# Reordered weight loading, weight folding and the first two context tiles in the prologue, across the sync, scalar, vector and tensor engines

A Trainium2 kernel in raw Bass, reviewed for correctness before it was run.

## The reference

~~~python
import numpy as np
import jax
import jax.numpy as jnp
def _softmax(x, axis=-1):
    return jax.nn.softmax(x, axis=axis)
def _gelu(x):
    return jax.nn.gelu(x, approximate=True)
def _silu(x):
    return jax.nn.silu(x)
def _sigmoid(x):
    return jax.nn.sigmoid(x)
def _layernorm(x, axis=-1, eps=1e-05):
    m = jnp.mean(x, axis=axis, keepdims=True)
    v = jnp.var(x, axis=axis, keepdims=True)
    return (x - m) / jnp.sqrt(v + eps)
def _scatter_add(tgt, idx, src, axis=0):
    return tgt.at[idx].add(src)
def _segment_sum(src, seg, n):
    return jax.ops.segment_sum(src, seg, n)
kernel_name = 'mk_pixart_resid_d1_seqx_r4_dd5409'
def setup_inputs(seed: int=0):
    np.random.seed(seed)
    _w = jnp.asarray
    def _rec_inputs():
        import jax
        import jax.numpy as jnp
        _rk = jax.random.key(seed)
        x = -0.003379 + 0.9984 * jax.random.normal(jax.random.fold_in(_rk, 1), (8, 256, 256), jnp.float32)
        _lenS = 256 - jax.random.randint(jax.random.fold_in(_rk, 7), (8,), 0, max(1, 256 // 4) + 1, jnp.int32)
        _lenS2 = 256 - jax.random.randint(jax.random.fold_in(_rk, 8), (8,), 0, max(1, 256 // 4) + 1, jnp.int32)
        cond_1024 = -0.0142567 + 1.00875 * jax.random.normal(jax.random.fold_in(_rk, 11), (8, 256), jnp.float32)
        _ctx_1024P = jax.random.normal(jax.random.fold_in(_rk, 12), (8, 16, 256), jnp.float32)
        _ctx_1024c = jax.random.dirichlet(jax.random.fold_in(_rk, 512), 0.3 * jnp.ones((16,), jnp.float32), (8, 256))
        _ctx_1024t = jnp.einsum('bsk,bkd->bsd', _ctx_1024c, _ctx_1024P)
        _ctx_1024t = _ctx_1024t * jax.lax.rsqrt(jnp.mean(jnp.square(_ctx_1024t)) + 1e-12) * 0.953939
        ctx_1024 = -5.72187e-05 + 0.999849 * (_ctx_1024t + 0.3 * jax.random.normal(jax.random.fold_in(_rk, 612), (8, 256, 256), jnp.float32))
        return (x, cond_1024, ctx_1024)
    x, cond_1024, ctx_1024 = _rec_inputs()
    def _L0_xcond_setup():
        import jax, jax.numpy as jnp
        import numpy as np
        B, N, K, D, T = (16, 1024, 16, 256, 3)
        EPS_ATTN = 1e-08
        LN_EPS = 1e-05
        def _ln(x, g, b):
            mu = jnp.mean(x, axis=-1, keepdims=True)
            var = jnp.mean(jnp.square(x - mu), axis=-1, keepdims=True)
            return (x - mu) * jax.lax.rsqrt(var + LN_EPS) * g + b
        key = jax.random.key(seed)
        ks = jax.random.split(key, 16)
        w = lambda k, i, o: jax.random.normal(k, (i, o), jnp.float32) * 0.02
        inp = {'x_cls': jax.random.normal(ks[0], (B, D), jnp.float32), 'x': jax.random.normal(ks[1], (B, N, D), jnp.float32), 'noise': jax.random.normal(ks[2], (B, K, D), jnp.float32), 'q_mu': jax.random.normal(ks[3], (1, 1, D), jnp.float32), 'q_logsig': jax.random.normal(ks[4], (1, 1, D), jnp.float32) * 0.02, 'lnkv_g': jnp.ones((D,), jnp.float32), 'lnkv_b': jnp.zeros((D,), jnp.float32), 'lnq_g': jnp.ones((D,), jnp.float32), 'lnq_b': jnp.zeros((D,), jnp.float32), 'lnm_g': jnp.ones((D,), jnp.float32), 'lnm_b': jnp.zeros((D,), jnp.float32), 'lnp_g': jnp.ones((D,), jnp.float32), 'lnp_b': jnp.zeros((D,), jnp.float32), 'wk': w(ks[5], D, D), 'bk': jnp.zeros((D,), jnp.float32), 'wv': w(ks[6], D, D), 'bv': jnp.zeros((D,), jnp.float32), 'wq': w(ks[7], D, D), 'bq': jnp.zeros((D,), jnp.float32), 'wu': w(ks[8], D, D), 'bu': jnp.zeros((D,), jnp.float32), 'w1': w(ks[9], D, D), 'b1': jnp.zeros((D,), jnp.float32), 'w2': w(ks[10], D, D), 'b2': jnp.zeros((D,), jnp.float32)}
        return inp
    _L0_xcond_all = _L0_xcond_setup()
    _L0_xcond_in = {k: v for k, v in _L0_xcond_all.items() if k in ('q_mu', 'q_logsig', 'lnkv_g', 'lnkv_b', 'lnq_g', 'lnq_b', 'lnm_g', 'lnm_b', 'lnp_g', 'lnp_b', 'wk', 'bk', 'wv', 'bv', 'wq', 'bq', 'wu', 'bu', 'w1', 'b1', 'w2', 'b2')}
    del _L0_xcond_all
    def _L0_ffn_setup():
        import jax, jax.numpy as jnp
        import numpy as np
        EPS = 1e-06
        LN_EPS = 1e-05
        def _absmean_core(W):
            gamma = jnp.mean(jnp.abs(W)) + EPS
            Ws = W / gamma
            Wq = jnp.sign(Ws) * jnp.minimum(jnp.round(jnp.abs(Ws)), 1.0)
            return (Wq, gamma)
        @jax.custom_vjp
        def absmean(W):
            return _absmean_core(W)[0]
        def _absmean_fwd(W):
            Wq, gamma = _absmean_core(W)
            return (Wq, gamma)
        def _absmean_bwd(gamma, g):
            return (g / gamma,)
        absmean.defvjp(_absmean_fwd, _absmean_bwd)
        def layernorm(x, w, b, eps=LN_EPS):
            mu = jnp.mean(x, axis=-1, keepdims=True)
            var = jnp.mean((x - mu) ** 2, axis=-1, keepdims=True)
            return (x - mu) * jax.lax.rsqrt(var + eps) * w + b
        key = jax.random.key(seed)
        k1, k2, k3 = jax.random.split(key, 3)
        d, h = (256, 1024)
        B, T = (8, 512)
        return {'x': jax.random.normal(k1, (B, T, d), jnp.float32), 'W_fc': jax.random.normal(k2, (h, d), jnp.float32), 'ln_w': jnp.ones((h,), jnp.float32), 'ln_b': jnp.zeros((h,), jnp.float32), 'W_proj': jax.random.normal(k3, (d, h), jnp.float32)}
    _L0_ffn_all = _L0_ffn_setup()
    _L0_ffn_in = {k: v for k, v in _L0_ffn_all.items() if k in ('W_fc', 'ln_w', 'ln_b', 'W_proj')}
    del _L0_ffn_all
    return {'x': x, 'cond_1024': cond_1024, 'ctx_1024': ctx_1024, 'L0_xcond_q_mu': _L0_xcond_in['q_mu'], 'L0_xcond_q_logsig': _L0_xcond_in['q_logsig'], 'L0_xcond_lnkv_g': _L0_xcond_in['lnkv_g'], 'L0_xcond_lnkv_b': _L0_xcond_in['lnkv_b'], 'L0_xcond_lnq_g': _L0_xcond_in['lnq_g'], 'L0_xcond_lnq_b': _L0_xcond_in['lnq_b'], 'L0_xcond_lnm_g': _L0_xcond_in['lnm_g'], 'L0_xcond_lnm_b': _L0_xcond_in['lnm_b'], 'L0_xcond_lnp_g': _L0_xcond_in['lnp_g'], 'L0_xcond_lnp_b': _L0_xcond_in['lnp_b'], 'L0_xcond_wk': _L0_xcond_in['wk'], 'L0_xcond_bk': _L0_xcond_in['bk'], 'L0_xcond_wv': _L0_xcond_in['wv'], 'L0_xcond_bv': _L0_xcond_in['bv'], 'L0_xcond_wq': _L0_xcond_in['wq'], 'L0_xcond_bq': _L0_xcond_in['bq'], 'L0_xcond_wu': _L0_xcond_in['wu'], 'L0_xcond_bu': _L0_xcond_in['bu'], 'L0_xcond_w1': _L0_xcond_in['w1'], 'L0_xcond_b1': _L0_xcond_in['b1'], 'L0_xcond_w2': _L0_xcond_in['w2'], 'L0_xcond_b2': _L0_xcond_in['b2'], 'L0_ffn_W_fc': _L0_ffn_in['W_fc'], 'L0_ffn_ln_w': _L0_ffn_in['ln_w'], 'L0_ffn_ln_b': _L0_ffn_in['ln_b'], 'L0_ffn_W_proj': _L0_ffn_in['W_proj']}
def reference(x, cond_1024, ctx_1024, L0_xcond_q_mu, L0_xcond_q_logsig, L0_xcond_lnkv_g, L0_xcond_lnkv_b, L0_xcond_lnq_g, L0_xcond_lnq_b, L0_xcond_lnm_g, L0_xcond_lnm_b, L0_xcond_lnp_g, L0_xcond_lnp_b, L0_xcond_wk, L0_xcond_bk, L0_xcond_wv, L0_xcond_bv, L0_xcond_wq, L0_xcond_bq, L0_xcond_wu, L0_xcond_bu, L0_xcond_w1, L0_xcond_b1, L0_xcond_w2, L0_xcond_b2, L0_ffn_W_fc, L0_ffn_ln_w, L0_ffn_ln_b, L0_ffn_W_proj):
    import jax
    import jax.numpy as jnp
    def _L0_xcond_ref(x_cls, x, noise, q_mu, q_logsig, lnkv_g, lnkv_b, lnq_g, lnq_b, lnm_g, lnm_b, lnp_g, lnp_b, wk, bk, wv, bv, wq, bq, wu, bu, w1, b1, w2, b2):
        import jax, jax.numpy as jnp
        import numpy as np
        B, N, K, D, T = (16, 1024, 16, 256, 3)
        EPS_ATTN = 1e-08
        LN_EPS = 1e-05
        def _ln(x, g, b):
            mu = jnp.mean(x, axis=-1, keepdims=True)
            var = jnp.mean(jnp.square(x - mu), axis=-1, keepdims=True)
            return (x - mu) * jax.lax.rsqrt(var + LN_EPS) * g + b
        scale = D ** (-0.5)
        x_in = _ln(x, lnkv_g, lnkv_b)
        k = x_in @ wk + bk
        v = x_in @ wv + bv
        slots = q_mu + jnp.exp(q_logsig) * noise
        for _ in range(T):
            prev = slots
            q = _ln(slots, lnq_g, lnq_b) @ wq + bq
            logits = jnp.einsum('bnd,bkd->bnk', k, q) / scale
            attn = jax.nn.softmax(logits, axis=-1) + EPS_ATTN
            attn = attn / jnp.sum(attn, axis=1, keepdims=True)
            upd = jnp.einsum('bnk,bnd->bkd', attn, v)
            slots = upd @ wu + bu + prev
            h = _ln(slots, lnm_g, lnm_b) @ w1 + b1
            slots = jax.nn.gelu(h, approximate=False) @ w2 + b2 + slots
            slots = _ln(slots + x_cls[:, None, :], lnp_g, lnp_b)
        return slots
    def _L0_ffn_ref(x, W_fc, ln_w, ln_b, W_proj):
        import jax, jax.numpy as jnp
        import numpy as np
        EPS = 1e-06
        LN_EPS = 1e-05
        def _absmean_core(W):
            gamma = jnp.mean(jnp.abs(W)) + EPS
            Ws = W / gamma
            Wq = jnp.sign(Ws) * jnp.minimum(jnp.round(jnp.abs(Ws)), 1.0)
            return (Wq, gamma)
        @jax.custom_vjp
        def absmean(W):
            return _absmean_core(W)[0]
        def _absmean_fwd(W):
            Wq, gamma = _absmean_core(W)
            return (Wq, gamma)
        def _absmean_bwd(gamma, g):
            return (g / gamma,)
        absmean.defvjp(_absmean_fwd, _absmean_bwd)
        def layernorm(x, w, b, eps=LN_EPS):
            mu = jnp.mean(x, axis=-1, keepdims=True)
            var = jnp.mean((x - mu) ** 2, axis=-1, keepdims=True)
            return (x - mu) * jax.lax.rsqrt(var + eps) * w + b
        h = jnp.einsum('btd,hd->bth', x, absmean(W_fc))
        h = jax.nn.gelu(h, approximate=False)
        h = layernorm(h, ln_w, ln_b)
        return jnp.einsum('bth,dh->btd', h, absmean(W_proj))
    x = x + _L0_xcond_ref(cond_1024, ctx_1024, _layernorm(x, axis=-1), L0_xcond_q_mu, L0_xcond_q_logsig, L0_xcond_lnkv_g, L0_xcond_lnkv_b, L0_xcond_lnq_g, L0_xcond_lnq_b, L0_xcond_lnm_g, L0_xcond_lnm_b, L0_xcond_lnp_g, L0_xcond_lnp_b, L0_xcond_wk, L0_xcond_bk, L0_xcond_wv, L0_xcond_bv, L0_xcond_wq, L0_xcond_bq, L0_xcond_wu, L0_xcond_bu, L0_xcond_w1, L0_xcond_b1, L0_xcond_w2, L0_xcond_b2)
    x = x + _L0_ffn_ref(_layernorm(x, axis=-1), L0_ffn_W_fc, L0_ffn_ln_w, L0_ffn_ln_b, L0_ffn_W_proj)
    return x
_drawn_inputs = setup_inputs
def setup_inputs(seed=0):
    import zlib
    import numpy as np
    out = dict(_drawn_inputs(seed))
    spreads = {'L0_xcond_lnkv_g': (1.0, 0.6),
     'L0_xcond_lnkv_b': (0.0, 0.729),
     'L0_xcond_lnq_g': (1.0, 0.6),
     'L0_xcond_lnq_b': (0.0, 0.8),
     'L0_xcond_lnm_g': (1.0, 0.6),
     'L0_xcond_lnm_b': (0.0, 0.8),
     'L0_xcond_lnp_g': (1.0, 0.2),
     'L0_xcond_lnp_b': (0.0, 0.1),
     'L0_xcond_bk': (0.0, 0.337),
     'L0_xcond_bv': (0.0, 0.321),
     'L0_xcond_bq': (0.0, 0.8),
     'L0_xcond_bu': (0.0, 0.1),
     'L0_xcond_b1': (0.0, 0.621),
     'L0_xcond_b2': (0.0, 0.1),
     'L0_ffn_ln_w': (1.0, 0.2),
     'L0_ffn_ln_b': (0.0, 0.1)}
    factors = {'L0_xcond_q_logsig': 8.0}
    for name, (base, spread) in spreads.items():
        noise = np.random.default_rng([zlib.crc32(name.encode()), seed]).standard_normal(out[name].shape)
        drawn = base * np.exp(spread * noise) if base else spread * noise
        out[name] = jnp.asarray(drawn.astype(out[name].dtype))
    for name, factor in factors.items():
        out[name] = (out[name] * factor).astype(out[name].dtype)
    return out
~~~

## The kernel before

This version passed the check below.

Parts that the change does not touch are left out, as marked.

~~~python
from contextlib import ExitStack
import concourse.bass as bass
from concourse import mybir
F32 = mybir.dt.float32
F16 = mybir.dt.float16
ALU = mybir.AluOpType
ACT = mybir.ActivationFunctionType
AX = mybir.AxisListType
B, N, K, D, H = 8, 256, 256, 256, 1024
ROUNDS = 3
P = 128
C2 = D // P
J2 = N // P
HT = H // P
HALF = 512
LOGIT_SCALE = float(D) ** 0.5
EPS_ATTN = 1e-8
LN_EPS = 1e-5
EPS_TERNARY = 1e-6
STEPS = 2 * B
LEAD = 7
WARM_UP = 11
SUM_STEP = 5
CHUNK = 2 * H * D // P // (ROUNDS - 1) // B
RING = 2
LOW, APPLY = (3, 2), (5, 3)
Q_STATS, Q_APPLY = 3, 2
STAT_SLOTS = 4 * 2 + 3 * B
COL = {name: C2 * i for i, name in enumerate(
    ["lnkv_g", "lnkv_b", "lnq_g", "lnm_g", "lnm_b", "bk", "bv", "b1"])}
COL_LNB = C2 * len(COL)
NCOL = COL_LNB + HT
ROW = {name: D * i for i, name in enumerate(["bu", "q_mu", "q_logsig", "lnp_g", "lnp_b", "b2"])}
ROWS_EARLY = 3 * D
ROW_LNW = D * len(ROW)
ROW_COND = ROW_LNW + H
NROW = ROW_COND + B * D
def build(nc, x, ctx_in, w_nat, w_tr, w_fc_t, w_proj_t, cols, rows, out):
    with ExitStack() as stack:
        def sb(name, shape, dt=F32):
            return stack.enter_context(nc.sbuf_tensor(name, [P] + shape, dt))
        def sem(name):
            return stack.enter_context(nc.semaphore(name))
        ps_t = [stack.enter_context(nc.psum_tensor(f"ps_t{i}", [P, HALF], F32)) for i in range(2)]
        ps_mid = [stack.enter_context(nc.psum_tensor(f"ps_mid{i}", [P, HALF], F32)) for i in range(2)]
        ps_low = [stack.enter_context(nc.psum_tensor(f"ps_low{i}", [P, 2, HALF], F32)) for i in range(2)]
        X = sb("X", [B, J2, D])
        S = sb("S", [B, J2, D])
        Y = sb("Y", [B, J2, D])
        XH = sb("XH", [B, J2, D])
        KT = sb("KT", [B, C2, N])
        V = sb("V", [B, J2, D + 2])
        XT = sb("XT", [2, C2, K])
        PR = sb("PR", [4, J2, K])
        GT = sb("GT", [4, C2, K])
# ... lines 56 to 85 left out
        def row(name):
            return rowv[:, ROW[name]:ROW[name] + D]
        def col(name, c):
            return colv[:, COL[name] + c:COL[name] + c + 1]
        WK, WV, WU, W1, W2 = range(5)
        TK, TQ, TV = range(3)
# ... lines 92 to 95 left out
        GC = KT[:, :, :, :].rearrange("p b c n -> p (b c n)")[:, 2 * H:4 * H].rearrange("p (r h) -> p r h", r=2)
        XR = PR[:, 0:2]
# ... lines 98 to 216 left out
        T_FFN = B + ROUNDS * STEPS
        def mlp_out(r, b):
            return ps_low[0][:, b % 2] if r == ROUNDS - 1 else ps_low[b % 2][:, 0]
        def bn_rows(dve, ln, at, tiles):
            dve.sem_inc(dve_held, 1)
            for j in range(J2):
                dve.bn_stats(ln.st[:, at, j, 0:6], tiles[:, j]).then_inc(ln.stats_done, 1)
        def bn_sum(dve, ln, n, at):
            if ln.slots == 2 and not early(n):
                dve.wait_ge(ln.coef, n + (ln.base - 1))
# ... lines 227 to 230 left out
        def ln_coef(pool, ln, n, at, shift=True):
# ... lines 232 to 237 left out
            pool.tensor_tensor(ln.ab[:, at, 0], ln.mv[:, at, :, 1], mhalf[:], ALU.pow).then_inc(ln.chain, 1)
            pool.tensor_scalar(ln.nm[:, at], ln.mv[:, at, :, 0], -1.0, 0.0, ALU.mult, ALU.add).then_inc(ln.chain, 1)
            pool.wait_ge(ln.chain, n * 2 + 2)
            pool.tensor_tensor(ln.ab[:, at, 1], ln.nm[:, at], ln.ab[:, at, 0], ALU.mult).then_inc(ln.coef, 1)
        def ln_apply(act, ln, n, at, src, dst, ready):
            act.wait_ge(ln.coef, n + (1 + ln.base))
# ... lines 244 to 247 left out
        def centre_gain(dve, ln, n, at, src, dst, gain, done):
            dve.wait_ge(ln.moments, J2 * n + J2)
            for j in range(J2):
                dve.scalar_tensor_tensor(out=dst[:, j], in0=src[:, j], scalar=ln.mv[:, at, j, 0:1], in1=gain,
                                         op0=ALU.subtract, op1=ALU.mult).then_inc(done, 1)
        def blocks_t(pe, dst, src):
            for c in range(C2):
                for j in range(J2):
                    last = pe.transpose(dst[:, c * K + j * P:c * K + (j + 1) * P],
                                        src[:, j, c * P:(c + 1) * P], ident[:])
            last.then_inc(t_ready, 1)
        def product(pe, dst, lhs_t, rhs, n=D):
            for m in range(2):
                for c in range(2):
                    last = pe.matmul(dst(m), lhs_t[:, c, m * P:(m + 1) * P], rhs[:, c, 0:n],
                                     start=(c == 0), stop=(c == 1))
            return last
        def staged(t, s, lags, last):
            found = [item(t, s, lag, last) for lag in lags]
            return [it for half, it in enumerate(found) if it and it[1] == half]
        def side(ps):
            return lambda m: ps[:, m * D:(m + 1) * D]
        def copy_xt(act, s, u):
            act.wait_ge(t_ready, s + 1)
            act.wait_ge(mid_ready, s + 1)
            act.activation(XT[:, u].rearrange("p c k -> p (c k)"), ps_t[u][:], ACT.Copy).then_inc(t_copied, 1)
        FOLD_CK, FOLD_CV, FOLD_K, FOLD_V, FOLD_ALL = 3, 8, 10, 12, 15
        TERN_ALL = (ROUNDS - 1) * B
        block = stack.enter_context(nc.Block())
        @block.sync
        def _(sp):
            def load(dst, src, s, b):
                if b >= 2:
                    sp.wait_ge(s[b % 2], 16 * (b // 2))
                sp.dma_start(flat(dst, b), src[b]).then_inc(s[b % 2], 16)
            load(S, c_v, ctx_in_sem, 0)
            load(S, c_v, ctx_in_sem, 1)
            sp.wait_ge(wk_in, 16)
            for b in range(B):
                load(X, x_v, x_in_sem, b)
                if b + 2 < B:
                    load(S, c_v, ctx_in_sem, b + 2)
            sp.dma_start(wn[:, W1:W2 + 1].rearrange("p w c d -> p w (c d)"),
                         w_nat[3:5].rearrange("w p n -> p w n")).then_inc(mlp_in, 16)
            sp.dma_start(rowv[:, ROWS_EARLY:], rows[ROWS_EARLY:].rearrange("(a n) -> a n", a=1)
                         .broadcast_to([P, NROW - ROWS_EARLY])).then_inc(rows_in, 16)
            sp.dma_start(wf[:, 0:C2 * H], w_fc_t).then_inc(ffn_in, 16)
            sp.dma_start(wf[:, C2 * H:], w_proj_t).then_inc(ffn_in, 16)
            with sp.Fori(0, B) as b:
                sp.wait_ge(o_done, 2 * b + 2)
                sp.dma_start(o_v[b], flat(X, b)).then_inc(stored, 16)
            sp.wait_ge(stored, 16 * B)
        @block.gpsimd
        def _(pool):
            pool.memset(ident[:], 0.0).then_inc(consts, 1)
            pool.memset(ones[:], 1.0).then_inc(consts, 1)
            pool.memset(mhalf[:], -0.5).then_inc(consts, 1)
            pool.memset(V[:, :, :, D:D + 1], 1.0).then_inc(consts, 1)
            pool.wait_ge(consts, 1)
            pool.affine_select(out=ident[:], in_=ident[:], compare_op=ALU.not_equal, fill=1.0, base=0,
                               pattern=[[-1, P]], channel_multiplier=1).then_inc(consts, 1)
            pool.wait_ge(consts, 5)
            pool.sem_inc(lni.coef, RING)
            def prologue(b, u, first, last):
                if last is None:
                    ln_coef(pool, lnc, b + 2, u)
                if first is None:
                    ln_coef(pool, lni, b - 2, u)
                if last is None or last < B - 1:
                    ln_coef(pool, lnx, b + 1, 1 - u, shift=False)
                pool.wait_ge(x_unit, b + 1)
                pool.sem_inc(pool_held, 1)
                pool.tensor_tensor(Y[:, b, 1], XH[:, b, 1], row("q_mu"), ALU.add).then_inc(y_ready, J2)
            ln_coef(pool, lnc, 0, 0)
            ln_coef(pool, lnc, 1, 1)
            ln_coef(pool, lnx, 0, 0, shift=False)
            pairs(prologue)
            def apply_f(b, u):
# ... lines 326 to 330 left out
                for j in range(J2):
                    pool.tensor_scalar(XR[:, u, j], X[:, b, j], lnf.ab[:, u, 0, j:j + 1], lnf.ab[:, u, 1, j:j + 1],
                                       ALU.mult, ALU.add).then_inc(xf_ready, 1)
            def rstd_g(r, rt):
                if not early(r):
# ... lines 336 to 338 left out
                pool.tensor_scalar(grstd[:, rt, 0:1], qsum[:, rt:rt + 1], 1.0, H * LN_EPS,
                                   ALU.mult, ALU.add).then_inc(g_chain, 1)
                pool.wait_ge(g_chain, 2 * r + 1)
                pool.tensor_tensor(grstd[:, rt, 1:2], grstd[:, rt, 0:1], mhalf[:, 0:1], ALU.pow).then_inc(g_chain, 1)
# ... lines 343 to 346 left out
            def ffn(b, u, rt, last=None):
                if rt == 0:
                    rstd_g(2 * b - 1, 1)
                else:
# ... lines 351 to 355 left out
                    pool.tensor_tensor(flat(X, b), flat(X, b), lnb_out[:].rearrange("p j d -> p (j d)"),
                                       ALU.add).then_inc(x1_shifted, 1)
            def into_ffn(s):
                if s == STEPS + 1:
# ... lines 360 to 366 left out
            def rounds(t, s, last):
                if s == 2 and t == 0 and not last:
                    pool.wait_ge(rows_in, 16)
                    for b in range(B):
                        pool.tensor_tensor(cond_row[:, b], cond_row[:, b], row("b2"), ALU.add).then_inc(c_ready, 1)
                    pool.wait_ge(c_ready, B)
                if t == 0 and not last and s < 2:
# ... lines 374 to 379 left out
                if it := item(t, s, 3 if last else 4, last):
                    r, half, b = it
                    if half == 1:
                        pool.wait_ge(p_scaled, r * (J2 * B) + (J2 * b + J2))
                        if last:
                            pool.wait_ge(x_shifted, J2 * b + J2)
                            for j in range(J2):
                                pool.tensor_tensor(X[:, b, j], X[:, b, j], XH[:, b, j], ALU.add)\
                                    .then_inc(x1_ready, 1)
                        else:
                            for j in range(J2):
                                pool.tensor_tensor(Y[:, b, j], XH[:, b, j], row("lnp_b"), ALU.add)\
                                    .then_inc(y_ready, 1)
                if it := item(t, s, -Q_STATS, last):
                    r, half, b = it
                    if half == 0 and s + Q_STATS >= STEPS:
                        ln_coef(pool, lnq, (r - 1) * B + b, b)
                if not last:
                    norm_coefs(t, s, last)
                if it := item(t, s, 5, last):
                    r, half, b = it
                    if half == 0:
                        pool.wait_ge(xm_ready, r * B + (b + 1))
                        for j in range(J2):
                            pool.tensor_tensor(S[:, b, j], S[:, b, j], cond_row[:, b], ALU.add)\
                                .then_inc(s_shifted, 1)
                if last:
                    into_ffn(s)
            in_rounds(rounds)
            def both(b, u, first, last):
                ffn(b, u, 0, last)
                ffn(b, u, 1, last)
            pairs(both, start=1)
            rstd_g(2 * B - 1, 1)
        @block.scalar
        def _(act):
            def load(dst, src, s):
                act.dma_start(dst, src).then_inc(s, 16)
            load(wt[:, TK:TQ + 1].rearrange("p w c d -> p w (c d)"), w_tr[0:2].rearrange("w p n -> p w n"), wkq_in)
            load(colv[:], cols, cols_in)
            load(wn[:, WK].rearrange("p c d -> p (c d)"), w_nat[0], wk_in)
            load(wn[:, WV:WU + 1].rearrange("p w c d -> p w (c d)"), w_nat[1:3].rearrange("w p n -> p w n"), wvu_in)
            load(wt[:, TV].rearrange("p c d -> p (c d)"), w_tr[2], wvu_in)
            load(rowv[:, 0:ROWS_EARLY], rows[0:ROWS_EARLY].rearrange("(a n) -> a n", a=1)
                 .broadcast_to([P, ROWS_EARLY]), bu_in)
            act.sem_inc(t_copied, RING)
            act.sem_inc(mid_read, 2 * RING)
            act.sem_inc(xq_ready, RING)
            ln_apply(act, lnc, 0, 0, S[:, 0], XR[:, 0], xc_ready)
            act.wait_ge(bu_in, 16)
            act.activation(row("q_logsig"), row("q_logsig"), ACT.Exp).then_inc(sig_ready, 1)
            copy_xt(act, 0, 0)
            ln_apply(act, lnc, 1, 1, S[:, 1], XR[:, 1], xc_ready)
            def prologue(b, u, first, last):
                if last is None or last < B - 1:
                    copy_xt(act, b + 1, 1 - u)
                if last is None:
                    ln_apply(act, lnc, b + 2, u, S[:, b + 2], XR[:, u], xc_ready)
                act.wait_ge(lnx.coef, b + 1)
                act.wait_ge(x_scaled, J2 * b + J2)
                act.activation(XH[:, b, 1], XH[:, b, 1], ACT.Copy, scale=lnx.ab[:, u, 0, 1:2]).then_inc(x_unit, 1)
                if first is None:
                    ln_apply(act, lni, b - 2, u, Y[:, b - 2], XH[:, b - 2], xq_ready)
                act.wait_ge(w_fold, FOLD_K)
                act.wait_ge(mid_ready, b + (1 + RING))
                for c in range(C2):
                    act.activation(KT[:, b, c], ps_mid[u][:, c * N:(c + 1) * N], ACT.Identity,
                                   bias=kbias[:, c:c + 1], scale=kgain[:, c:c + 1]).then_inc(mid_read, 1)
            pairs(prologue)
            def copy_high(b, u):
                act.wait_ge(t_ready, b + (T_FFN + 1))
                if not early(b):
                    act.wait_ge(f1_ready, 4 * b - 4)
                act.activation(XTh[:, u].rearrange("p c k -> p (c k)"), ps_t[0][:], ACT.Copy).then_inc(xth_ready, 1)
            def gelu(r, rt):
                act.wait_ge(f1_ready, 2 * r + 2)
                if not early(r):
                    act.wait_ge(gc_done, r - 1)
                act.activation(Gf[:, rt], ps_low[1 - rt][:].rearrange("p h n -> p (h n)"), ACT.Gelu,
                               accum_out=gsum[:, rt:rt + 1]).then_inc(gelu_done, 1)
            def square(r, rt):
# ... lines 461 to 480 left out
            def into_ffn(s):
                if s == STEPS - 4:
                    act.wait_ge(lnb_prod, 1)
                    act.activation(lnb_row[0:1, :], ps_low[1][0:1, 1, 0:D], ACT.Copy).then_inc(lnb_copied, 1)
                if s == STEPS - 3:
                    act.wait_ge(lnb_prod, 2)
                    for j in range(J2):
                        act.activation(lnb_out[:, j], ps_low[1][:, 1, D:2 * D], ACT.Copy).then_inc(lnb_copied, 1)
                if s == STEPS - 1:
                    copy_high(0, 0)
# ... lines 491 to 511 left out
            def rounds(t, s, last):
# ... lines 513 to 530 left out
                if it := mid:
# ... lines 532 to 536 left out
                    else:
                        act.wait_ge(mid_ready, n + (1 + RING))
                    if b >= 4:
                        act.wait_ge(low_ready, n - 4 + 1)
                    for j in range(2):
                        src = ps_mid[b % 2][:, j * K:(j + 1) * K]
                        if half == 0:
                            act.activation(dst[:, b % 4, j], src, ACT.Exp, bias=nmax[:, b, j:j + 1],
                                           accum_out=rsum[:, b, j:j + 1]).then_inc(mid_read, 1)
                        else:
                            act.activation(dst[:, b % 4, j], src, ACT.Gelu, bias=b1fold[:, j:j + 1])\
                               .then_inc(mid_read, 1)
                    if half == 1 and b == B - 1 and r < ROUNDS - 1:
                        act.activation(exp_set[0:1, :], ones[0:1, 0:1], ACT.Exp)
# ... lines 551 to 553 left out
                    into_ffn(s)
            in_rounds(rounds)
            def both(b, u, first, last):
                ffn(b, u, 0, last)
                ffn(b, u, 1, last)
            pairs(both, start=1)
            for h in range(2):
                high_half(2 * B - 1, 1, h)
        @block.vector
        def _(dve):
            dve.sem_inc(low_read, 2 * RING)
            dve.memset(stats[:, :, :, 6:8], 0.0).then_inc(stats_set, 1)
            dve.memset(stats[:, :, :, 8:9], D * LN_EPS).then_inc(stats_set, 1)
            dve.wait_ge(stats_set, 2)
            def rows_c(b, u):
                dve.wait_ge(ctx_in_sem[u], 8 * b + (16 - 8 * u))
                bn_rows(dve, lnc, u, S[:, b])
            def rows_x(b, u):
                dve.wait_ge(x_in_sem[u], 8 * b + (16 - 8 * u))
                bn_rows(dve, lnx, u, X[:, b])
            def rows_y(b, u):
                dve.wait_ge(y_half, b + 1)
                dve.wait_ge(y_ready, J2 * b + J2)
                bn_rows(dve, lni, u, Y[:, b])
            for b in range(2):
                rows_c(b, b)
                bn_sum(dve, lnc, b, b)
            dve.wait_ge(cols_in, 16)
            dve.wait_ge(w_prod, 1)
            for c in range(C2):
                dve.tensor_scalar(Wkq[:, c], ps_mid[0][:, c * D:(c + 1) * D], col("lnkv_g", c), None,
                                  ALU.mult).then_inc(w_fold, 1)
            dve.wait_ge(w_prod, 2)
            dve.tensor_tensor(ckv[:, 0:2, 0], ps_low[0][:, 0, 0:2], colv[:, COL["bk"]:COL["bk"] + 2],
                              ALU.add).then_inc(w_fold, 1)
            for c in range(C2):
                dve.tensor_scalar(kgain[:, c:c + 1], col("lnq_g", c), LOGIT_SCALE, None, ALU.mult).then_inc(w_fold, 1)
            dve.wait_ge(w_prod, 3)
            for c in range(C2):
                dve.tensor_scalar(Wvu[:, c], ps_mid[1][:, c * D:(c + 1) * D], col("lnkv_g", c), None,
                                  ALU.mult).then_inc(w_fold, 1)
            dve.wait_ge(w_prod, 4)
            dve.tensor_tensor(ckv[:, 2:4, 0], ps_low[0][:, 1, 0:2], colv[:, COL["bv"]:COL["bv"] + 2],
                              ALU.add).then_inc(w_fold, 1)
            dve.wait_ge(w_fold, FOLD_CV)
            dve.wait_ge(consts, 5)
            for c in range(C2):
                dve.tensor_scalar(bcol[:, c], ones[:], ckv[:, 2 + c], None, ALU.mult).then_inc(cv_spread, 1)
            dve.wait_ge(w_prod, 5)
            for c in range(C2):
                dve.tensor_scalar(kbias[:, c:c + 1], ps_low[1][:, 0, c:c + 1], col("lnq_g", c), LOGIT_SCALE,
                                  ALU.mult, ALU.mult).then_inc(w_fold, 1)
            rows_x(0, 0)
            bn_sum(dve, lnx, 0, 0)
            dve.wait_ge(bu_in, 16)
            dve.wait_ge(w_prod, 6)
            for j in range(J2):
                dve.tensor_tensor(vbias[:, j], ps_low[1][:, 1, 0:D], row("bu"), ALU.add).then_inc(w_fold, 1)
            dve.wait_ge(sig_ready, 1)
            def prologue(b, u, first, last):
                if last is None:
                    rows_c(b + 2, u)
                if first is None:
                    rows_y(b - 2, u)
                if last is None:
                    bn_sum(dve, lnc, b + 2, u)
                if last is None or last < B - 1:
                    rows_x(b + 1, 1 - u)
                if first is None:
                    bn_sum(dve, lni, b - 2, u)
                centre_gain(dve, lnx, b, u, X[:, b], XH[:, b], row("q_logsig"), x_scaled)
                if last is None or last < B - 1:
                    bn_sum(dve, lnx, b + 1, 1 - u)
                dve.wait_ge(low_ready, b + 1)
                if isinstance(b, int) and b == 0:
                    dve.wait_ge(w_fold, FOLD_V)
                dve.tensor_tensor(V[:, b, :, 0:D], ps_low[u][:, 0].rearrange("p (j d) -> p j d", j=J2), vbias[:],
                                  ALU.add).then_inc(low_read, 2)
                dve.wait_ge(lnx.coef, b + 1)
                dve.wait_ge(x_scaled, J2 * b + J2)
                dve.scalar_tensor_tensor(out=Y[:, b, 0], in0=XH[:, b, 0], scalar=lnx.ab[:, u, 0, 0:1],
                                         in1=row("q_mu"), op0=ALU.mult, op1=ALU.add).then_inc(y_half, 1)
            pairs(prologue)
            def w1_fold():
                dve.wait_ge(mlp_in, 16)
                for c in range(C2):
                    dve.tensor_scalar(W1g[:, c], wn[:, W1, c], col("lnm_g", c), None, ALU.mult).then_inc(w_fold, 1)
                dve.wait_ge(w_prod, 7)
                dve.tensor_tensor(b1fold[:], ps_low[0][:, 1, 0:2], colv[:, COL["b1"]:COL["b1"] + 2],
                                  ALU.add).then_inc(w_fold, 1)
                dve.tensor_copy(lnbh[:], colv[:, COL_LNB:COL_LNB + HT]).then_inc(lnb_parts, 1)
                dve.wait_ge(lnb_parts, 1)
                dve.tensor_tensor(lnbl[:], colv[:, COL_LNB:COL_LNB + HT], lnbh[:], ALU.subtract).then_inc(lnb_parts, 1)
            def stats_f(b, u):
                dve.wait_ge(x1_ready, J2 * b + J2)
# ... lines 649 to 656 left out
            def centre(r, rt):
# ... lines 658 to 665 left out
                dve.scalar_tensor_tensor(out=GC[:, rt], in0=Gf[:, rt], scalar=gneg[:, rt:rt + 1],
                                         in1=rowv[:, ROW_LNW:ROW_LNW + H],
                                         op0=ALU.add, op1=ALU.mult).then_inc(gc_done, 1)
            def low_half(r, rt, h):
                dve.wait_ge(gth_ready, 2 * r + (h + 1))
# ... lines 671 to 675 left out
            def result(b, r, rt, ps=ps_t[1]):
# ... lines 677 to 679 left out
                dve.scalar_tensor_tensor(out=X[:, b, rt], in0=ps[:, 0:D], scalar=grstd[:, rt, 2:3],
                                         in1=X[:, b, rt], op0=ALU.mult, op1=ALU.add).then_inc(o_done, 1)
            def ffn(b, u, rt, last=None):
                r = 2 * b + rt
# ... lines 684 to 694 left out
            def shift_x(b):
                for j in range(J2):
                    dve.tensor_tensor(X[:, b, j], X[:, b, j], row("lnp_b"), ALU.add).then_inc(x_shifted, 1)
            def before_tail(s):
                if s == STEPS - 1:
# ... lines 700 to 716 left out
            def rounds(t, s, last):
# ... lines 718 to 729 left out
                def scale_rows(it):
                    r, half, b = it
                    dve.wait_ge(mid_read, ring(r, half, b) * 2 + (2 + 2 * RING))
                    dve.reciprocal(rinv[:, b], rsum[:, b]).then_inc(rinv_ready, 1)
                    dve.wait_ge(rinv_ready, r * B + (b + 1))
                    for j in range(J2):
                        dve.tensor_scalar(PR[:, b % 4, j], PR[:, b % 4, j], rinv[:, b, j:j + 1], EPS_ATTN,
                                          ALU.mult, ALU.add).then_inc(attn_ready, 1)
                def row_max(it):
                    r, half, b = it
                    dve.wait_ge(mid_ready, ring(r, half, b) + (1 + RING))
                    dve.tensor_reduce(nmax[:, b], ps_mid[b % 2][:].rearrange("p (j k) -> p j k", j=J2), AX.X,
                                      ALU.max, negate=True).then_inc(max_ready, 1)
                def mlp_moments(r, b):
                    dve.wait_ge(low_read, 2 * ring(r, 1, b) + (2 + 2 * RING))
                    bn_rows(dve, lnp, b, S[:, b])
                    bn_sum(dve, lnp, r * B + b, b)
# ... lines 747 to 768 left out
                for at, (r, half, b) in enumerate(tail):
                    n = ring(r, half, b)
                    ps = ps_low[b % 2]
                    fold = part is not None and at == 0
                    dve.wait_ge(low_ready, n + 1)
                    if half == 0:
                        dve.reciprocal(cinv[:, b], ps[:, :, D:D + 1]).then_inc(cinv_ready, 1)
# ... lines 776 to 779 left out
                        for j in range(J2):
                            dve.scalar_tensor_tensor(out=S[:, b, j], in0=ps[:, j, 0:D], scalar=cinv[:, b, j],
                                                     in1=Y[:, b, j], op0=ALU.mult, op1=ALU.add).then_inc(low_read, 1)
                        ln = lnm
                    else:
                        dve.wait_ge(s_shifted, r * (J2 * B) + (J2 * b + J2))
                        dve.tensor_tensor(flat(S, b), mlp_out(r, b), flat(S, b), ALU.add).then_inc(low_read, 2)
                        if change:
                            scale_rows(item(t, s + 1, 2, last))
# ... lines 789 to 791 left out
                        ln = lnp
                    dve.wait_ge(low_read, 2 * n + (2 + 2 * RING))
                    bn_rows(dve, ln, b, S[:, b])
                    if fold:
# ... lines 796 to 799 left out
                if head and s == SUM_STEP:
                    dve.tensor_scalar(thr[:, 0], ps_low[0][:, 1, D + 2:D + 4], 1.0 / (H * D), EPS_TERNARY,
                                      ALU.mult, ALU.add).then_inc(thr_ready, 1)
                    dve.wait_ge(thr_ready, 1)
                    dve.tensor_scalar(thr[:, 1], thr[:, 0], -0.5, None, ALU.mult).then_inc(thr_ready, 1)
                    dve.wait_ge(thr_ready, 2)
                    dve.tensor_scalar(thr[:, 0], thr[:, 1], -1.0, None, ALU.mult).then_inc(thr_ready, 1)
                    dve.wait_ge(thr_ready, 3)
                if head and s == 1:
# ... lines 809 to 821 left out
            def both(b, u, first, last):
                ffn(b, u, 0, last)
                ffn(b, u, 1, last)
            pairs(both, start=1)
            for h in range(2):
                low_half(2 * B - 1, 1, h)
            result(B - 1, 2 * B - 2, 0)
            result(B - 1, 2 * B - 1, 1, ps_t[0])
        @block.tensor
        def _(pe):
            pe.sem_inc(mid_ready, RING)
            def column(dst, w, v):
                for m in range(C2):
                    for c in range(C2):
                        last = pe.matmul(dst[:, m:m + 1], w[:, c, m * P:(m + 1) * P], v(c),
                                         start=(c == 0), stop=(c == C2 - 1))
                return last
            def context_t(b, u):
                pe.wait_ge(xc_ready, b + 1)
                pe.wait_ge(t_copied, b + 1)
                blocks_t(pe, ps_t[u], XR[:, u])
            pe.wait_ge(consts, 2)
            for _ in range(WARM_UP):
                pe.matmul(ps_t[1][:, 0:P], ones[:], ones[:], start=True, stop=True)
            pe.wait_ge(wkq_in, 16)
            product(pe, side(ps_mid[0]), wt[:, TK], wt[:, TQ]).then_inc(w_prod, 1)
            pe.wait_ge(cols_in, 16)
            pe.wait_ge(wk_in, 16)
            column(ps_low[0][:, 0], wn[:, WK], lambda c: col("lnkv_b", c)).then_inc(w_prod, 1)
            pe.wait_ge(wvu_in, 32)
            product(pe, side(ps_mid[1]), wt[:, TV], wn[:, WU]).then_inc(w_prod, 1)
            column(ps_low[0][:, 1], wn[:, WV], lambda c: col("lnkv_b", c)).then_inc(w_prod, 1)
            pe.wait_ge(consts, 5)
            context_t(0, 0)
            pe.wait_ge(w_fold, FOLD_CK)
            column(ps_low[1][:, 0], wt[:, TQ], lambda c: ckv[:, c]).then_inc(w_prod, 1)
            pe.wait_ge(cv_spread, 2)
            for c in range(C2):
                last = pe.matmul(ps_low[1][:, 1, 0:D], bcol[:, c], wn[:, WU, c], start=(c == 0), stop=(c == C2 - 1))
            last.then_inc(w_prod, 1)
            def keys_values(b, u):
                pe.wait_ge(t_copied, b + (1 + RING))
                if isinstance(b, int) and b == 0:
                    pe.wait_ge(w_fold, FOLD_V)
                pe.wait_ge(low_read, 2 * b + 2)
                product(pe, side(ps_low[u][:, 0]), XT[:, u], Wvu).then_inc(low_ready, 1)
                pe.wait_ge(mid_read, 2 * b + 2)
                product(pe, side(ps_mid[u]), Wkq, XT[:, u]).then_inc(mid_ready, 1)
            def prologue(b, u, first, last):
                if last is None or last < B - 1:
                    context_t(b + 1, 1 - u)
                keys_values(b, u)
            pairs(prologue)
            pe.wait_ge(mlp_in, 16)
            pe.wait_ge(low_read, 2 * (B - 1) + 2 * RING)
            column(ps_low[0][:, 1], wn[:, W1], lambda c: col("lnm_b", c)).then_inc(w_prod, 1)
            def rows_t(b, u):
                pe.wait_ge(xf_ready, 2 * b + 2)
                if isinstance(b, int) and b == 0:
                    pe.wait_ge(t_copied, T_FFN + RING)
                else:
                    pe.wait_ge(xtl_ready, b)
                blocks_t(pe, ps_t[0], XR[:, u])
            def fc(b, u, r, rt):
                if rt == 0:
                    pe.wait_ge(xtl_ready, b + 1)
                if isinstance(r, int) and r == 0:
                    pe.wait_ge(low_read, 2 * (T_FFN - B) + 2 * RING)
                    pe.wait_ge(lnb_copied, 3)
                elif isinstance(r, int) and r == 1:
                    pe.wait_ge(low_read, 2 * T_FFN + 2 * RING)
                else:
                    pe.wait_ge(gelu_done, r - 1)
                for h in range(2):
                    parts = [(c, part) for c in range(C2) for part in (XTh, XTl)]
                    for k, (c, part) in enumerate(parts):
                        last = pe.matmul(ps_low[1 - rt][:, h], part[:, u, c, rt * P:(rt + 1) * P],
                                         WfT[:, c, h * HALF:(h + 1) * HALF], start=(k == 0), stop=(k == 3))
                    last.then_inc(f1_ready, 1)
            def hidden_t(r, rt):
                pe.wait_ge(gc_done, r + 1)
                for h in range(2):
                    if isinstance(r, int) and r == 0:
                        pe.wait_ge(mid_read, 2 * T_FFN + 2 * RING)
                    else:
                        pe.wait_ge(gtl_ready, 2 * r + (h - 1))
# ... lines 908 to 952 left out
            def rounds(t, s, last):
                if it := item(t, s, 0, last):
                    r, half, b = it
                    if half == 0:
                        pe.wait_ge(xq_ready, r * B + (b + 1 + RING))
                    else:
                        pe.wait_ge(xm_ready, r * B + (b + 1))
                    pe.wait_ge(t_copied, ring(r, half, b) + 1)
                    blocks_t(pe, ps_t[b % 2], XH[:, b])
                if it := item(t, s, 1, last):
                    r, half, b = it
                    n = ring(r, half, b)
                    pe.wait_ge(t_copied, n + (1 + RING))
                    pe.wait_ge(mid_read, 2 * n + 2)
                    if half == 0:
                        product(pe, side(ps_mid[b % 2]), KT[:, b], XT[:, b % 2]).then_inc(mid_ready, 1)
                    else:
                        product(pe, side(ps_mid[b % 2]), W1g, XT[:, b % 2]).then_inc(mid_ready, 1)
                if last and s == STEPS - 1:
                    rows_t(0, 0)
                for r, half, b in staged(t, s, LOW, last):
                    n = ring(r, half, b)
                    ps = ps_low[b % 2]
                    if half == 0:
                        pe.wait_ge(attn_ready, r * (J2 * B) + (J2 * b + J2))
                        pe.wait_ge(low_read, 2 * n + 2)
                        if t == 0 and s == 3 and not last:
                            pe.wait_ge(w_fold, FOLD_ALL)
                        if t == 0 and s == SUM_STEP and not last:
                            pe.wait_ge(mag_ready, 2)
                            pe.matmul(ps[:, 1, D + 2:D + 4], ones[:], absum[:], start=True, stop=True)
                        product(pe, lambda m: ps[:, m, 0:D + 1], PR[:, b % 4], V[:, b], D + 1).then_inc(low_ready, 1)
                    else:
                        pe.wait_ge(mid_read, 2 * n + (2 + 2 * RING))
                        pe.wait_ge(low_read, 2 * n + 2)
                        product(pe, side(mlp_out(r, b)), GT[:, b % 4], wn[:, W2]).then_inc(low_ready, 1)
                if last:
                    into_ffn(s)
# ... lines 991 to 998 left out
def kernel(**inputs):
# ... lines 1000 to 1021 left out
    aps = [nc.dram_tensor(k, v.shape, mybir.dt.from_np(v.dtype), kind="ExternalInput").ap() for k, v in arrays.items()]
    out = nc.dram_tensor("out", g["x"].shape, F32, kind="ExternalOutput").ap()
# ... lines 1024 to 1027 left out
~~~

## The change

The change shortens the start-up of the kernel. The weight loads are split over two DMA queues and ordered by first use, both folded weight products are issued before the bias columns, and context tile 0 runs through its value and key products before the bias chain is complete. The vector engine interleaves the row statistics with the folds, and the `w_fold` thresholds are renumbered to match. The peeled work for tile 0 and the transpose of tile 1 leave the tensor engine's prologue loop, and fewer warm-up matmuls are issued.

~~~diff
--- before.py
+++ after.py
@@ -18,9 +18,9 @@
 LN_EPS = 1e-5
 EPS_TERNARY = 1e-6
 STEPS = 2 * B
 LEAD = 7
-WARM_UP = 11
+WARM_UP = 6
 SUM_STEP = 5
 CHUNK = 2 * H * D // P // (ROUNDS - 1) // B
 RING = 2
 LOW, APPLY = (3, 2), (5, 3)
@@ -270,20 +270,21 @@
         def copy_xt(act, s, u):
             act.wait_ge(t_ready, s + 1)
             act.wait_ge(mid_ready, s + 1)
             act.activation(XT[:, u].rearrange("p c k -> p (c k)"), ps_t[u][:], ACT.Copy).then_inc(t_copied, 1)
-        FOLD_CK, FOLD_CV, FOLD_K, FOLD_V, FOLD_ALL = 3, 8, 10, 12, 15
+        FOLD_W, FOLD_C, FOLD_K, FOLD_V, FOLD_ALL = 6, 8, 10, 12, 15
         TERN_ALL = (ROUNDS - 1) * B
         block = stack.enter_context(nc.Block())
         @block.sync
         def _(sp):
             def load(dst, src, s, b):
                 if b >= 2:
                     sp.wait_ge(s[b % 2], 16 * (b // 2))
                 sp.dma_start(flat(dst, b), src[b]).then_inc(s[b % 2], 16)
+            sp.dma_start(wt[:, TQ].rearrange("p c d -> p (c d)"), w_tr[1]).then_inc(wkq_in, 16)
             load(S, c_v, ctx_in_sem, 0)
             load(S, c_v, ctx_in_sem, 1)
-            sp.wait_ge(wk_in, 16)
+            sp.wait_ge(wvu_in, 16)
             for b in range(B):
                 load(X, x_v, x_in_sem, b)
                 if b + 2 < B:
                     load(S, c_v, ctx_in_sem, b + 2)
@@ -414,22 +415,22 @@
         @block.scalar
         def _(act):
             def load(dst, src, s):
                 act.dma_start(dst, src).then_inc(s, 16)
-            load(wt[:, TK:TQ + 1].rearrange("p w c d -> p w (c d)"), w_tr[0:2].rearrange("w p n -> p w n"), wkq_in)
+            load(wt[:, TK].rearrange("p c d -> p (c d)"), w_tr[0], wkq_in)
             load(colv[:], cols, cols_in)
-            load(wn[:, WK].rearrange("p c d -> p (c d)"), w_nat[0], wk_in)
-            load(wn[:, WV:WU + 1].rearrange("p w c d -> p w (c d)"), w_nat[1:3].rearrange("w p n -> p w n"), wvu_in)
             load(wt[:, TV].rearrange("p c d -> p (c d)"), w_tr[2], wvu_in)
+            load(wn[:, WU].rearrange("p c d -> p (c d)"), w_nat[2], wvu_in)
+            load(wn[:, WK:WV + 1].rearrange("p w c d -> p w (c d)"), w_nat[0:2].rearrange("w p n -> p w n"), wk_in)
             load(rowv[:, 0:ROWS_EARLY], rows[0:ROWS_EARLY].rearrange("(a n) -> a n", a=1)
                  .broadcast_to([P, ROWS_EARLY]), bu_in)
             act.sem_inc(t_copied, RING)
             act.sem_inc(mid_read, 2 * RING)
             act.sem_inc(xq_ready, RING)
             ln_apply(act, lnc, 0, 0, S[:, 0], XR[:, 0], xc_ready)
+            copy_xt(act, 0, 0)
             act.wait_ge(bu_in, 16)
             act.activation(row("q_logsig"), row("q_logsig"), ACT.Exp).then_inc(sig_ready, 1)
-            copy_xt(act, 0, 0)
             ln_apply(act, lnc, 1, 1, S[:, 1], XR[:, 1], xc_ready)
             def prologue(b, u, first, last):
                 if last is None or last < B - 1:
                     copy_xt(act, b + 1, 1 - u)
@@ -574,38 +575,38 @@
             def rows_y(b, u):
                 dve.wait_ge(y_half, b + 1)
                 dve.wait_ge(y_ready, J2 * b + J2)
                 bn_rows(dve, lni, u, Y[:, b])
-            for b in range(2):
-                rows_c(b, b)
-                bn_sum(dve, lnc, b, b)
+            rows_c(0, 0)
+            bn_sum(dve, lnc, 0, 0)
             dve.wait_ge(cols_in, 16)
+            for c in range(C2):
+                dve.tensor_scalar(kgain[:, c:c + 1], col("lnq_g", c), LOGIT_SCALE, None, ALU.mult).then_inc(w_fold, 1)
             dve.wait_ge(w_prod, 1)
             for c in range(C2):
                 dve.tensor_scalar(Wkq[:, c], ps_mid[0][:, c * D:(c + 1) * D], col("lnkv_g", c), None,
                                   ALU.mult).then_inc(w_fold, 1)
+            rows_c(1, 1)
+            bn_sum(dve, lnc, 1, 1)
             dve.wait_ge(w_prod, 2)
-            dve.tensor_tensor(ckv[:, 0:2, 0], ps_low[0][:, 0, 0:2], colv[:, COL["bk"]:COL["bk"] + 2],
-                              ALU.add).then_inc(w_fold, 1)
-            for c in range(C2):
-                dve.tensor_scalar(kgain[:, c:c + 1], col("lnq_g", c), LOGIT_SCALE, None, ALU.mult).then_inc(w_fold, 1)
-            dve.wait_ge(w_prod, 3)
             for c in range(C2):
                 dve.tensor_scalar(Wvu[:, c], ps_mid[1][:, c * D:(c + 1) * D], col("lnkv_g", c), None,
                                   ALU.mult).then_inc(w_fold, 1)
+            rows_x(0, 0)
             dve.wait_ge(w_prod, 4)
-            dve.tensor_tensor(ckv[:, 2:4, 0], ps_low[0][:, 1, 0:2], colv[:, COL["bv"]:COL["bv"] + 2],
+            dve.tensor_tensor(ckv[:, 0:2, 0], ps_low[0][:, 1, 0:2], colv[:, COL["bk"]:COL["bk"] + 2],
                               ALU.add).then_inc(w_fold, 1)
-            dve.wait_ge(w_fold, FOLD_CV)
+            dve.tensor_tensor(ckv[:, 2:4, 0], ps_low[0][:, 1, 2:4], colv[:, COL["bv"]:COL["bv"] + 2],
+                              ALU.add).then_inc(w_fold, 1)
+            bn_sum(dve, lnx, 0, 0)
+            dve.wait_ge(w_fold, FOLD_C)
             dve.wait_ge(consts, 5)
             for c in range(C2):
                 dve.tensor_scalar(bcol[:, c], ones[:], ckv[:, 2 + c], None, ALU.mult).then_inc(cv_spread, 1)
             dve.wait_ge(w_prod, 5)
             for c in range(C2):
                 dve.tensor_scalar(kbias[:, c:c + 1], ps_low[1][:, 0, c:c + 1], col("lnq_g", c), LOGIT_SCALE,
                                   ALU.mult, ALU.mult).then_inc(w_fold, 1)
-            rows_x(0, 0)
-            bn_sum(dve, lnx, 0, 0)
             dve.wait_ge(bu_in, 16)
             dve.wait_ge(w_prod, 6)
             for j in range(J2):
                 dve.tensor_tensor(vbias[:, j], ps_low[1][:, 1, 0:D], row("bu"), ALU.add).then_inc(w_fold, 1)
@@ -842,36 +843,44 @@
                 blocks_t(pe, ps_t[u], XR[:, u])
             pe.wait_ge(consts, 2)
             for _ in range(WARM_UP):
                 pe.matmul(ps_t[1][:, 0:P], ones[:], ones[:], start=True, stop=True)
-            pe.wait_ge(wkq_in, 16)
+            pe.wait_ge(wkq_in, 32)
             product(pe, side(ps_mid[0]), wt[:, TK], wt[:, TQ]).then_inc(w_prod, 1)
+            pe.wait_ge(wvu_in, 32)
+            product(pe, side(ps_mid[1]), wt[:, TV], wn[:, WU]).then_inc(w_prod, 1)
+            def values(b, u):
+                pe.wait_ge(t_copied, b + (1 + RING))
+                pe.wait_ge(low_read, 2 * b + 2)
+                product(pe, side(ps_low[u][:, 0]), XT[:, u], Wvu).then_inc(low_ready, 1)
+            def keys(b, u):
+                pe.wait_ge(mid_read, 2 * b + 2)
+                product(pe, side(ps_mid[u]), Wkq, XT[:, u]).then_inc(mid_ready, 1)
+            pe.wait_ge(consts, 5)
+            context_t(0, 0)
             pe.wait_ge(cols_in, 16)
             pe.wait_ge(wk_in, 16)
-            column(ps_low[0][:, 0], wn[:, WK], lambda c: col("lnkv_b", c)).then_inc(w_prod, 1)
-            pe.wait_ge(wvu_in, 32)
-            product(pe, side(ps_mid[1]), wt[:, TV], wn[:, WU]).then_inc(w_prod, 1)
-            column(ps_low[0][:, 1], wn[:, WV], lambda c: col("lnkv_b", c)).then_inc(w_prod, 1)
-            pe.wait_ge(consts, 5)
-            context_t(0, 0)
-            pe.wait_ge(w_fold, FOLD_CK)
+            column(ps_low[0][:, 1, 0:2], wn[:, WK], lambda c: col("lnkv_b", c)).then_inc(w_prod, 1)
+            pe.wait_ge(w_fold, FOLD_W)
+            values(0, 0)
+            column(ps_low[0][:, 1, 2:4], wn[:, WV], lambda c: col("lnkv_b", c)).then_inc(w_prod, 1)
+            keys(0, 0)
+            pe.wait_ge(w_fold, FOLD_C)
             column(ps_low[1][:, 0], wt[:, TQ], lambda c: ckv[:, c]).then_inc(w_prod, 1)
+            context_t(1, 1)
             pe.wait_ge(cv_spread, 2)
             for c in range(C2):
                 last = pe.matmul(ps_low[1][:, 1, 0:D], bcol[:, c], wn[:, WU, c], start=(c == 0), stop=(c == C2 - 1))
             last.then_inc(w_prod, 1)
-            def keys_values(b, u):
-                pe.wait_ge(t_copied, b + (1 + RING))
-                if isinstance(b, int) and b == 0:
-                    pe.wait_ge(w_fold, FOLD_V)
-                pe.wait_ge(low_read, 2 * b + 2)
-                product(pe, side(ps_low[u][:, 0]), XT[:, u], Wvu).then_inc(low_ready, 1)
-                pe.wait_ge(mid_read, 2 * b + 2)
-                product(pe, side(ps_mid[u]), Wkq, XT[:, u]).then_inc(mid_ready, 1)
             def prologue(b, u, first, last):
+                if b == 0:
+                    return
                 if last is None or last < B - 1:
                     context_t(b + 1, 1 - u)
-                keys_values(b, u)
+                if b == 1:
+                    pe.wait_ge(w_fold, FOLD_K)
+                values(b, u)
+                keys(b, u)
             pairs(prologue)
             pe.wait_ge(mlp_in, 16)
             pe.wait_ge(low_read, 2 * (B - 1) + 2 * RING)
             column(ps_low[0][:, 1], wn[:, W1], lambda c: col("lnm_b", c)).then_inc(w_prod, 1)
~~~

## The check

The check is the build for the chip, then a run in the instruction-level simulator with its race detector on. The run must end, and the outputs must be finite and agree with the reference within bounds. The ways it can end:

A. it passes
B. a data race: two accesses to the same memory (SBUF, PSUM or DRAM) that nothing orders, a PSUM bank conflict among them
C. a semaphore race: a wait that different increments can meet, or an increment or clear that is not ordered with a wait and can change what the wait sees
D. deadlock or hang: instructions wait on each other for ever, whether the build finds the cycle, the simulator stops, or the run times out
E. NaN or inf turns up in an output or on the way
F. wrong values: finite, but they differ from the reference by more than the check allows
G. a read of memory that was never written or still holds another tile's data, or an access out of bounds
H. the build refuses the kernel: no space, an operand or instruction that the hardware rules do not allow, or a check of the builder such as low-precision accumulation
I. the chip stops the program with an error

## The review, before the run

**`w_fold`, incremented only by the vector engine, in order.**
- The new sequence is kgain 1–2, Wkq 3–4, Wvu 5–6, ckv 7–8, kbias 9–10, vbias 11–12, then W1g and b1fold to 15.
- `FOLD_W` = 6 covers Wkq and Wvu before `values(0, 0)` and `keys(0, 0)`.
- `FOLD_C` = 8 covers both ckv halves before `bcol` and before the `ps_low[1][:, 0]` column.
- `FOLD_K` = 10 covers kgain and kbias for the scalar engine.
- `FOLD_V` = 12 and `FOLD_ALL` = 15 keep their meaning.

**`w_prod`.** The order is now kq 1, vu 2, ck 3, cv 4, then 5, 6, 7. The vector waits 1, 2, 4, 5, 6, 7 match. The wait for 4 covers both columns read into ckv.

**DMA semaphores.**
- `wkq_in` gets 16 from the sync queue and 16 from the scalar queue, and the wait is for 32, the full total.
- `wvu_in` holds TV and WU, and both waits are for 32.
- `wk_in` carries WK and WV in one transfer and is waited on before the first column.
- Source and destination slices agree: `w_nat[0:2]` to `WK:WV + 1`, `w_nat[2]` to WU, `w_tr[1]` to TQ.

**PSUM, one bank at a time.**
- `ps_mid[0]`: the vector engine reads it for Wkq (counts 3–4). `keys(0, 0)` rewrites it after 6.
- `ps_mid[1]`: it is read for Wvu (counts 5–6). `keys(1, 1)` writes it later still.
- `ps_low[0][:, 0]`: no column lands here now, so `values(0, 0)` writes a free bank. `values(2, 0)` waits for `low_read` 6, which is after V(0).
- `ps_low[0][:, 1]`: columns 0:2 and 2:4 are closed groups. A later `start` clears bits, not data, so the first pair survives. No reader runs before `w_prod` 4. The tensor engine next writes this bank after `FOLD_C`.
- `ps_low[1][:, 0]`: kbias reads it, and `values(1, 1)` waits for `FOLD_K`.
- `ps_low[1][:, 1]`: vbias reads it after `w_prod` 6, and the tensor engine's next writes, to `ps_t[0]` and `ps_low[1][:, 0]`, go to other banks.
- `ps_t[1]`: the warm-up and `context_t(1, 1)` are both on the tensor engine, and nothing reads the warm-up.

**Buffers used twice.**
- `XT[0]`: `copy_xt(2, 0)` waits for `mid_ready` 3, which is `keys(0)`. `values(0)` precedes that in order.
- `XR[0]`: it is rewritten only after `copy_xt(0, 0)` has waited for `t_ready` 1.
- `context_t(2, 0)` waits for `t_copied` 3.

**Deadlock.**
- The tensor engine needs `w_fold` 6, hence context tiles 0 and 1 loaded and `w_prod` 2, which is already issued.
- `values(0, 0)` needs `t_copied` 3 from `copy_xt(0, 0)`, now ahead of the Exp. That copy needs only `context_t(0, 0)`.
- The vector engine waits for x tile 0 and then `w_prod` 4. The x load needs only `wvu_in`.
- `context_t(1, 1)` needs `xc_ready` 2, which needs lnc statistics made before the ckv step.
- No cycle appears. Totals for `low_ready`, `mid_ready`, `t_ready` and `low_read` per tile are unchanged.

**Numerics and initialisation.** The same products are formed from the same operands. Every column read has been written.

**Least trusted place.** This is `if b == 0: return` and `if b == 1:` in the tensor engine's `prologue`. Other code writes `isinstance(b, int) and b == 0`. If `pairs` passes a loop register and `==` yields a truthy object, the tensor engine would emit nothing for the middle tiles and the scalar engine would wait on `t_ready` for ever. A comparison that refuses truth-testing would stop the build instead.

`pairs` is not shown, but it takes no engine, while every visible helper outside the engine blocks that emits instructions takes one. That suggests a Python loop with integer `b`. The rounds code also tests `t == 0` and `r == ROUNDS - 1` bare in a version that passed. The danger is therefore limited to a `pairs` that makes a hardware loop while the rounds are unrolled.

Chances: A 0.73, B 0.05, C 0.02, D 0.10, E 0.01, F 0.02, G 0.01, H 0.05, I 0.01.

Forecast: A

## The result

The version failed with a semaphore race.

~~~text
SemaphoreRace: SP (I-56) waits for semaphore $109 wvu_in >= 16, which can be met by Activation (I-925) (incremented it to 16) and also by Activation (I-926) (incremented it to 32): on hardware the wait may pass after either.
~~~

## The repair

A later version passed the same check. Against the failing version:

~~~diff
--- before.py
+++ after.py
@@ -277,19 +277,19 @@
         @block.sync
         def _(sp):
             def load(dst, src, s, b):
                 if b >= 2:
                     sp.wait_ge(s[b % 2], 16 * (b // 2))
                 sp.dma_start(flat(dst, b), src[b]).then_inc(s[b % 2], 16)
             sp.dma_start(wt[:, TQ].rearrange("p c d -> p (c d)"), w_tr[1]).then_inc(wkq_in, 16)
             load(S, c_v, ctx_in_sem, 0)
             load(S, c_v, ctx_in_sem, 1)
-            sp.wait_ge(wvu_in, 16)
+            sp.wait_ge(wkq_in, 32)
             for b in range(B):
                 load(X, x_v, x_in_sem, b)
                 if b + 2 < B:
                     load(S, c_v, ctx_in_sem, b + 2)
             sp.dma_start(wn[:, W1:W2 + 1].rearrange("p w c d -> p w (c d)"),
                          w_nat[3:5].rearrange("w p n -> p w n")).then_inc(mlp_in, 16)
             sp.dma_start(rowv[:, ROWS_EARLY:], rows[ROWS_EARLY:].rearrange("(a n) -> a n", a=1)
                          .broadcast_to([P, NROW - ROWS_EARLY])).then_inc(rows_in, 16)
             sp.dma_start(wf[:, 0:C2 * H], w_fc_t).then_inc(ffn_in, 16)
~~~

## Why

The fault is in the sync engine's block:

`sp.wait_ge(wvu_in, 16)`

After the change, `wvu_in` is raised by two transfers that the scalar engine issues back to back:

- `load(wt[:, TV].rearrange("p c d -> p (c d)"), w_tr[2], wvu_in)`
- `load(wn[:, WU].rearrange("p c d -> p (c d)"), w_nat[2], wvu_in)`

The `load` helper there ends in `.then_inc(s, 16)`, so the total is 32. No wait stands between the two issues, so both transfers can be in flight together. A wait for 16 then asks for half of a total that two unordered increments build.

The message says exactly this. The semaphore reached 16 with one Activation instruction (I-925) and 32 with the next (I-926). The wait on SP (I-56) can be met by either.

The value 16 does not name the first transfer. The Trainium skill's page "DMA: Bandwidth & Descriptors" explains why. Up to 16 DMA engines each post their own share of a transfer's 16, and completion is not FIFO per issuing engine. So 16 can be a mix of parts of both.

The old line, `sp.wait_ge(wk_in, 16)`, was sound. In the old version `wk_in` had one transfer, WK, so 16 was its whole count. The change moved WK into a later joint transfer with WV and pointed the sync engine's wait at `wvu_in`, keeping the number 16. `wvu_in` already had two transfers in the old version, and the tensor engine already waited for 32.

The repair changes this one line to `sp.wait_ge(wkq_in, 32)`. In the new version `wkq_in` gets 16 from the sync queue's TQ load and 16 from the scalar queue's TK load. So 32 is the full total, and it is reached only when both transfers have landed. No single increment and no mixture can stand in for it.

This is a cure and does not merely quiet the checker, because the wait now has one meaning. It adds no cycle. The TQ load is issued earlier on the same sync queue, and TK is the scalar engine's first load with no wait in front of it. The repaired version passed.

The repair also moves the point at which the x loads start, from the TV and WU transfers to the TK and TQ transfers. That shift is not what removes the race. `sp.wait_ge(wvu_in, 32)` would also name a full total, by the same reasoning; not run.

The rest of the change took no part in the message. This covers the renumbered `w_fold` thresholds, the reordered columns, the peeled `values(0, 0)` and `keys(0, 0)`, and the shorter warm-up. All of it stays as it was in the version that passed.

The evidence does not settle which of the two start points is faster.

## On a chip

On a chip the wait could pass before either the TV or the WU transfer was complete, as the skill's DMA page describes for two transfers that share one semaphore. In the code shown this would only shift the start of the x loads: the sync engine's later transfers neither read nor overwrite those weights, and the tensor engine still waits for the full 32 before it uses them. No chip run is shown.

## The review in hindsight

The step that went wrong is "`wvu_in` holds TV and WU, and both waits are for 32." The review correctly found two transfers on the semaphore, then stated for its waits a threshold that one of them does not have. After the change the printed waits on `wvu_in` are `pe.wait_ge(wvu_in, 32)` and `sp.wait_ge(wvu_in, 16)`. The second is an added line of the diff itself.

The deadlock paragraph came past the same line again with "The x load needs only `wvu_in`." That names the semaphore but drops its value.

Listing every wait with its number beside the total of 32 would have shown a partial threshold over two unordered loads. Case C got a chance of 0.02. The place named as least trusted was the `b == 0` and `b == 1` tests in the tensor engine's `prologue`. Those tests stayed unchanged in the version that passed.

## What to carry to other kernels

When loads are regrouped over semaphores, list for each semaphore every increment and every wait with its number, on all engines, including waits that only pace the issue of other transfers. If two DMAs on one semaphore can be in flight together, check each threshold against their full total, because a partial count does not say which transfer has landed. A wait moved to another semaphore needs its number worked out again from that semaphore's own increments.
